# Source-row broadcasts finished before the first attention sweep, with their PSUM copies split between the Scalar and Vector engines and the prologue reordered

A Trainium2 kernel in raw Bass, reviewed for correctness before it was run.

## The reference

~~~python
import numpy as np
import jax
import jax.numpy as jnp
def _softmax(x, axis=-1):
    return jax.nn.softmax(x, axis=axis)
def _gelu(x):
    return jax.nn.gelu(x, approximate=True)
def _silu(x):
    return jax.nn.silu(x)
def _sigmoid(x):
    return jax.nn.sigmoid(x)
def _layernorm(x, axis=-1, eps=1e-05):
    m = jnp.mean(x, axis=axis, keepdims=True)
    v = jnp.var(x, axis=axis, keepdims=True)
    return (x - m) / jnp.sqrt(v + eps)
def _scatter_add(tgt, idx, src, axis=0):
    return tgt.at[idx].add(src)
def _segment_sum(src, seg, n):
    return jax.ops.segment_sum(src, seg, n)
kernel_name = 'mk_adj_ffn_d1_adj_r2_a7df5e'
def setup_inputs(seed: int=0):
    np.random.seed(seed)
    _w = jnp.asarray
    def _rec_inputs():
        import jax
        import jax.numpy as jnp
        _gk = jax.random.key(seed)
        x = -0.000929 + 1 * jax.random.normal(jax.random.fold_in(_gk, 1), (2048, 128), jnp.float32)
        _w = (1.0 + jnp.arange(2048, dtype=jnp.float32)) ** (-0.5)
        _w = _w / _w.mean()
        _pij = jnp.clip(0.00195312 * _w[:, None] * _w[None, :], 0.0, 1.0)
        _a = jax.random.uniform(jax.random.fold_in(_gk, 2), (2048, 2048)) < _pij
        _a = jnp.logical_or(_a, jnp.eye(2048, dtype=bool))
        _af = _a.astype(jnp.float32)
        adj = _af
        return (x, adj)
    x, adj = _rec_inputs()
    def _L0_gnn_setup():
        import jax, jax.numpy as jnp
        import numpy as np
        ALPHA = 0.2
        NEG_INF = -9000000000000000.0
        LN_EPS = 1e-05
        N = 2048
        IN_F = 128
        OUT_F = 128
        HEADS = 4
        HEAD_DIM = OUT_F // HEADS
        EDGE_PROB = 0.02
        key = jax.random.key(seed)
        kx, ka, kw, kav = jax.random.split(key, 4)
        x = jax.random.normal(kx, (N, IN_F), dtype=jnp.float32)
        adj = jax.random.bernoulli(ka, EDGE_PROB, (N, N)).astype(jnp.float32)
        adj = jnp.maximum(adj, jnp.eye(N, dtype=jnp.float32))
        def xavier(k, shape, gain=1.414):
            fan_in, fan_out = (shape[0], shape[1])
            bound = gain * np.sqrt(6.0 / (fan_in + fan_out))
            return jax.random.uniform(k, shape, jnp.float32, -bound, bound)
        W = xavier(kw, (IN_F, OUT_F))
        a = xavier(kav, (2 * HEAD_DIM, 1))
        gamma = jnp.ones((OUT_F,), dtype=jnp.float32)
        beta = jnp.zeros((OUT_F,), dtype=jnp.float32)
        return {'x': x, 'adj': adj, 'W': W, 'a': a, 'gamma': gamma, 'beta': beta}
    _L0_gnn_all = _L0_gnn_setup()
    _L0_gnn_in = {k: v for k, v in _L0_gnn_all.items() if k in ('W', 'a', 'gamma', 'beta')}
    del _L0_gnn_all
    def _L0_ffn_setup():
        import jax, jax.numpy as jnp
        import numpy as np
        D_MODEL = 128
        N_EXPERTS = 16
        HIDDEN = 256
        SCALE = 0.02
        key = jax.random.key(seed)
        ks = jax.random.split(key, 5)
        x = jax.random.normal(ks[0], (4, 4096, D_MODEL), dtype=jnp.float32)
        gate_w = jax.random.normal(ks[1], (D_MODEL, N_EXPERTS), dtype=jnp.float32) * SCALE
        gate_b = jnp.zeros((N_EXPERTS,), dtype=jnp.float32)
        w1 = jax.random.normal(ks[2], (N_EXPERTS, D_MODEL, HIDDEN), dtype=jnp.float32) * SCALE
        w2 = jax.random.normal(ks[3], (N_EXPERTS, D_MODEL, HIDDEN), dtype=jnp.float32) * SCALE
        w3 = jax.random.normal(ks[4], (N_EXPERTS, HIDDEN, D_MODEL), dtype=jnp.float32) * SCALE
        return {'x': x, 'gate_w': gate_w, 'gate_b': gate_b, 'w1': w1, 'w2': w2, 'w3': w3}
    _L0_ffn_all = _L0_ffn_setup()
    _L0_ffn_in = {k: v for k, v in _L0_ffn_all.items() if k in ('gate_w', 'gate_b', 'w1', 'w2', 'w3')}
    del _L0_ffn_all
    return {'x': x, 'adj': adj, 'L0_gnn_W': _L0_gnn_in['W'], 'L0_gnn_a': _L0_gnn_in['a'], 'L0_gnn_gamma': _L0_gnn_in['gamma'], 'L0_gnn_beta': _L0_gnn_in['beta'], 'L0_ffn_gate_w': _L0_ffn_in['gate_w'], 'L0_ffn_gate_b': _L0_ffn_in['gate_b'], 'L0_ffn_w1': _L0_ffn_in['w1'], 'L0_ffn_w2': _L0_ffn_in['w2'], 'L0_ffn_w3': _L0_ffn_in['w3']}
def reference(x, adj, L0_gnn_W, L0_gnn_a, L0_gnn_gamma, L0_gnn_beta, L0_ffn_gate_w, L0_ffn_gate_b, L0_ffn_w1, L0_ffn_w2, L0_ffn_w3):
    import jax
    import jax.numpy as jnp
    def _L0_gnn_ref(x, adj, W, a, gamma, beta):
        import jax, jax.numpy as jnp
        import numpy as np
        ALPHA = 0.2
        NEG_INF = -9000000000000000.0
        LN_EPS = 1e-05
        N = 2048
        IN_F = 128
        OUT_F = 128
        HEADS = 4
        HEAD_DIM = OUT_F // HEADS
        EDGE_PROB = 0.02
        n = x.shape[0]
        head_dim = a.shape[0] // 2
        heads = W.shape[1] // head_dim
        h = (x @ W).reshape(n, heads, head_dim)
        src = jnp.einsum('nhd,d->nh', h, a[:head_dim, 0])
        dst = jnp.einsum('nhd,d->nh', h, a[head_dim:, 0])
        e = src[:, :, None] + dst.T[None, :, :]
        e = jnp.where(e > 0, e, ALPHA * e)
        mask = adj[:, None, :] > 0
        e = jnp.where(mask, e, NEG_INF)
        attn = jax.nn.softmax(e, axis=-1)
        out = jnp.einsum('nhm,mhd->nhd', attn, h)
        out = out.reshape(n, heads * head_dim)
        mu = jnp.mean(out, axis=-1, keepdims=True)
        var = jnp.var(out, axis=-1, keepdims=True)
        out = (out - mu) / jnp.sqrt(var + LN_EPS) * gamma + beta
        return out
    def _L0_ffn_ref(x, gate_w, gate_b, w1, w2, w3):
        import jax, jax.numpy as jnp
        import numpy as np
        D_MODEL = 128
        N_EXPERTS = 16
        HIDDEN = 256
        SCALE = 0.02
        n_experts = w1.shape[0]
        logits = jnp.einsum('bsd,de->bse', x, gate_w) + gate_b
        probs = jax.nn.softmax(logits, axis=-1)
        top_probs, top_idx = jax.lax.top_k(probs, 2)
        top_probs = top_probs / jnp.sum(top_probs, axis=-1, keepdims=True)
        dispatch = jnp.sum(jax.nn.one_hot(top_idx, n_experts, dtype=x.dtype) * top_probs[..., None], axis=-2)
        h1 = jnp.einsum('bsd,edh->bseh', x, w1)
        h2 = jnp.einsum('bsd,edh->bseh', x, w2)
        hidden = jax.nn.silu(h1) * h2
        expert_out = jnp.einsum('bseh,eho->bseo', hidden, w3)
        return jnp.einsum('bseo,bse->bso', expert_out, dispatch)
    x = x + _L0_gnn_ref(_layernorm(x, axis=-1), adj, L0_gnn_W, L0_gnn_a, L0_gnn_gamma, L0_gnn_beta)
    x = x + _L0_ffn_ref(_layernorm(x, axis=-1)[None], L0_ffn_gate_w, L0_ffn_gate_b, L0_ffn_w1, L0_ffn_w2, L0_ffn_w3)[0]
    return x
_drawn_inputs = setup_inputs
def setup_inputs(seed=0):
    import zlib
    import numpy as np
    out = dict(_drawn_inputs(seed))
    spreads = {'L0_gnn_gamma': (1.0, 0.2), 'L0_gnn_beta': (0.0, 0.1), 'L0_ffn_gate_b': (0.0, 0.8)}
    factors = {'L0_ffn_gate_w': 8.0, 'L0_ffn_w1': 8.0, 'L0_ffn_w2': 8.0, 'L0_ffn_w3': 8.0}
    for name, (base, spread) in spreads.items():
        noise = np.random.default_rng([zlib.crc32(name.encode()), seed]).standard_normal(out[name].shape)
        drawn = base * np.exp(spread * noise) if base else spread * noise
        out[name] = jnp.asarray(drawn.astype(out[name].dtype))
    for name, factor in factors.items():
        out[name] = (out[name] * factor).astype(out[name].dtype)
    return out
~~~

## The kernel before

This version passed the check below.

Parts that the change does not touch are left out, as marked.

~~~python
from contextlib import ExitStack
import concourse.bass as bass
from concourse import mybir
F32 = mybir.dt.float32
BF16 = mybir.dt.bfloat16
I32 = mybir.dt.int32
ALU = mybir.AluOpType
ACT = mybir.ActivationFunctionType
AX = mybir.AxisListType
P = 128
EPS = 1e-5
SHIFT = 60.0
STEEP = 1e20
BIG = 3.0e38
class Chain:
    def __init__(self, engine, sem):
        self.engine, self.sem, self.n = engine, sem, 0
    def post(self, instruction):
        self.n += 1
        instruction.then_inc(self.sem, 1)
    def wait(self):
        self.engine.wait_ge(self.sem, self.n)
# ... lines 23 to 25 left out
RING = 8
class Tile:
# ... lines 28 to 37 left out
    def within(self, total):
        return not self.known() or 0 <= self.count() < total
def wait_from_first(engine, sem, value):
    if not isinstance(value, int) or value > 0:
        engine.wait_ge(sem, value)
def build(nc, x, adj, w, a, gamma, beta, gate_w, gate_b, w1, w2, w3, out):
    N, D = x.shape
    T = N // P
    HD = a.shape[0] // 2
    H = w.shape[1] // HD
    E, _, F = w1.shape
    C1 = HD + 1
    C2 = 2 * C1
    BLK = 2
    BT = T // BLK
    BW = BT * P
    Q = -(-(2 * T + E - 1) // RING) * RING
    REGION = N + P
    ROW = D + 2
    ADJ = 3
    RS, RZ = 4, 8
    ON_DVE = [[3, 7, 11, 15], []]
    ON_ACT = [[n for n in range(T) if n not in ON_DVE[blk]] for blk in range(BLK)]
    FC = F // P
# ... lines 62 to 65 left out
    TR_AT, LOGITS_AT, RANKS_AT = 43, 47, 54
    CHOOSE_AT, SLOTS_AT = 49, 57
    XN2T_AT, ROWS2_AT, WEIGHTS_AT = [47, 48], 46, 55
    xg = nc.dram_tensor("slots", (E * REGION, ROW), F32, kind="Internal").ap()
    yg = nc.dram_tensor("expert_rows", (2 * N, D), F32, kind="Internal").ap()
# ... lines 71 to 74 left out
    with ctx:
        def sb(name, shape, dt=F32):
            return ctx.enter_context(nc.sbuf_tensor(name, shape, dt))
        def sem(name):
            return ctx.enter_context(nc.semaphore(name))
        R1 = sb("R1", [P, 8192])
        srcb = sb("srcb", [P, H, BLK, BW])
        maskT = sb("maskT", [P, BLK, T, BW], BF16)
        feat = sb("feat", [P, H, T, 3, C2], BF16)
        ring = sb("ring", [P, 4096])
        S0 = sb("S0", [P, T, H, C1])
        HW = D + 2 * H
        S1 = sb("S1", [P, BT * H * C2 + T * HW])
        def adj_slot(tile):
            return tile % ADJ if tile < BT else (2 if tile % 2 == 0 else 0)
        adj_t = [R1[:, 0:N], R1[:, N:2 * N], R1[:, 6144:6144 + N]]
        mask_t = [R1[:, 4096 + 1024 * r:5120 + 1024 * r].bitcast(BF16) for r in range(2)]
        w12 = R1[:, :].rearrange("p (e f) -> p e f", e=E)
        step_t = [ring[:, 512 * r:512 * (r + 1)].bitcast(BF16) for r in range(RS)]
        z_t = [place[:, 2048 + 512 * r:2048 + 512 * (r + 1)].bitcast(BF16) for place in (ring, R1) for r in range(4)]
        x_sb = S1[:, 0:T * D].rearrange("p (t d) -> p t d", t=T)
        hh = S1[:, BT * H * C2:BT * H * C2 + T * HW].rearrange("p (t c) -> p t c", t=T)
        s0_flat = S0[:, :, :, :].rearrange("p t h c -> p (t h c)")
# ... lines 98 to 101 left out
        half = [maskT[:, b, :, :].rearrange("p t n -> p (t n)").bitcast(F32) for b in range(BLK)]
        xn = half[1][:, 0:T * D].rearrange("p (t d) -> p t d", t=T)
        xnT = half[1][:, 2048:4096]
        w_src = half[1][:, 4096:4096 + H * P].rearrange("p (h c) -> p h c", h=H)
        wT = half[1][:, 4096 + H * P:4096 + (H + 1) * P]
        ones_f = half[1][:, 4096 + (H + 1) * P:4096 + (H + 2) * P]
        w3_all = half[1][:, 0:4096]
# ... lines 109 to 114 left out
        row_k = [[S1[:, 2112 * b + BT * ROW * k:2112 * b + BT * ROW * (k + 1)].rearrange("p (t c) -> p t c", t=BT)
                  for k in range(2)] for b in range(BLK)]
        flat = srcb[:, :, :, :].rearrange("p h b n -> p (h b n)")
        xgT_t = [flat[:, P * r:P * (r + 1)] for r in range(4)]
        y_t = [flat[:, 512 + P * r:512 + P * (r + 1)] for r in range(4)]
# ... lines 120 to 124 left out
        w_ext = sb("w_ext", [P, HW])
        a_blk = sb("a_blk", [P, 2 * H])
        ident = sb("ident", [P, P])
        ident_b = sb("ident_b", [P, P], BF16)
# ... lines 129 to 162 left out
        banks = ctx.enter_context(nc.psum_tensor("banks", [P, 8, 512], F32))
        P8 = [banks[:, k, :] for k in range(8)]
        s_xld, s_wld, s_ald, s_gld = sem("x_loaded"), sem("w_loaded"), sem("a_loaded"), sem("gb_loaded")
        s_ablk = sem("a_blk_zeroed")
        s_adj = [sem(f"adj_loaded{r}") for r in range(ADJ)]
        s_const = sem("constants_built")
        s_pool = sem("pool_steps")
        s_dve = sem("dve_steps")
        s_var = sem("variance_ready")
        s_rstd = sem("rstd_ready")
        s_xn = sem("xn_ready")
        s_tr = sem("transposes_done")
        s_xnT = sem("xnT_ready")
        s_wT = sem("wT_psum")
        s_wTs = sem("wT_sbuf")
        s_wa = sem("wa_psum")
        s_wext = sem("w_ext_ready")
        s_h = sem("h_psum")
        s_hs = sem("h_sbuf")
        s_src = sem("src_psum")
        s_srcs = sem("src_sbuf")
        s_dloc = sem("dloc_ready")
        s_dmax = sem("dmax_ready")
        s_dn = sem("exp_inputs_ready")
        s_exp = sem("exps_ready")
        s_f = sem("features_ready")
        s_part = sem("feature_parts_copied")
        s_cut = sem("first_heads_cut")
        s_cut2 = sem("last_heads_cut")
        s_num = sem("numerators_ready")
        s_norm = sem("attention_normalised")
        s_x1 = sem("x1_ready")
        s_mask = sem("mask_made")
        s_mtr = sem("mask_transposed")
        s_mT = sem("maskT_written")
        s_s0 = sem("s0_psum")
        s_s0f = sem("s0_evacuated")
        s_step = sem("step_made")
# ... lines 201 to 250 left out
        slot_i = sb("slot_i", [P, BLK, 2, BT], I32)
        eid_f = sb("eid_f", [1, Q])
        eid = sb("eid", [1, 4 + Q + 4], I32)
        at_f = sb("at_f", [1, Q])
        live = sb("live", [1, Q])
        place = sb("place", [1, Q], I32)
        off_e = sb("off_e", [1, E])
        pad_f = sb("pad_f", [1, E])
        pad_at = sb("pad_at", [1, E], I32)
        block = ctx.enter_context(nc.Block())
        def parts_of(h):
            return [feat[:, h, :, k, :] for k in range(3)], f_pair[h // 2][:, h % 2, :, :, :]
        def times_columns(engine, h):
            _, f = parts_of(h)
            return engine.tensor_tensor(f[:, :, :, 0:HD],
                                        hh[:, :, HD * h:HD * (h + 1)].unsqueeze(2).to_broadcast([P, T, 2, HD]),
                                        f[:, :, :, HD:C1].to_broadcast([P, T, 2, HD]), ALU.mult)
        def joined(f):
            return f.rearrange("p t b c -> p t (b c)")
        def sums_at(t):
            return S0[:, t, :, :] if isinstance(t, int) else S0[:, bass.ds(t, 1), :, :].rearrange("p a h c -> p (a h) c")
        def numerators(engine, chain, blk):
            of = slice(BT * blk, BT * (blk + 1))
            sums = S0[:, of, :, :]
            s1B = s1[blk][:, :, :, 0:C1].rearrange("p h t c -> p t h c")
            s1D = s1[blk][:, :, :, C1:C2].rearrange("p h t c -> p t h c")
            chain.post(engine.tensor_tensor(sums, sums, s1D, ALU.subtract))
            chain.post(engine.tensor_tensor(s1B, s1B, eA[:, of, :].unsqueeze(3).to_broadcast([P, BT, H, C1]), ALU.mult))
            chain.wait()
            chain.run(engine.tensor_tensor(sums, sums, eC[:, of, :].unsqueeze(3).to_broadcast([P, BT, H, C1]), ALU.mult))
            engine.tensor_tensor(sums, sums, s1B, ALU.add).then_inc(s_num, 1)
        def residual(engine, chain, blk):
            chain.run(engine.tensor_tensor(normed, normed, gam[:, :].unsqueeze(1).to_broadcast([P, BT, D]), ALU.mult))
            of = slice(BT * blk, BT * (blk + 1))
            engine.tensor_tensor(x1[:, of, :], normed, x_again[:, of, :], ALU.add).then_inc(s_x1, 1)
        def over_tiles(engine, step):
            for c in range(RING):
                step(Tile(0, c))
            with engine.Fori(1, Q // RING) as k:
                for c in range(RING):
                    step(Tile(k, c))
# ... lines 292 to 294 left out
        def _(sp):
            sp.dma_start(x_sb, x_v).then_inc(s_xld, 16)
            sp.dma_start(w_ext[:, 0:D], w).then_inc(s_wld, 16)
            for tile in range(BT):
# ... lines 299 to 327 left out
            def load_tile(tile):
                at = place[0:1, tile.c:tile.c + 1] if tile.known() else place[0:1, bass.ds(tile.count(), 1)]
                at = sp.value_load(at, min_val=0, max_val=E * REGION - P)
                if not tile.known():
# ... lines 332 to 349 left out
        def _(pool):
            g = nc.gpsimd
            chain = Chain(pool, s_pool)
            g.memset(a_blk[:, :], 0.0).then_inc(s_ablk, 1)
            for tile, value in ((ident, 0.0), (neg_half, -0.5), (ones_f, 1.0), (before, 1.0), (ones_b, 1.0),
                                (pad_rows, 0.0), (lt_e, 1.0)):
# ... lines 356 to 364 left out
            for tile, step, count, first in ((first_e, -1, E, E), (k128, P, T, 0), (qtile, 1, Q, 0),
                                             (region, REGION, E, 0), (e_row, 1, E, 0)):
                chain.post(g.iota(tile[:], pattern=[[step, count]], base=first, channel_multiplier=0,
                                  allow_small_or_imprecise_dtypes=True))
            chain.post(g.iota(goes_to[:], pattern=[[1, 2], [2 * P, T]], base=0, channel_multiplier=2))
            chain.post(g.iota(pad_rows[:, D:D + 1].bitcast(I32), pattern=[[0, 1]], base=2 * N, channel_multiplier=0))
            chain.run(g.memset(eid[:], 0))
            def root(k, width):
                pool.wait_ge(s_var, k)
                g.tensor_tensor(rstd[:, 0:width], vare[:, 0:width], neg_half[:, 0:width], ALU.pow).then_inc(s_rstd, 1)
            root(1, T)
            pool.wait_ge(s_dloc, 1)
# ... lines 377 to 386 left out
            def scatter(blk, k):
                pool.wait_ge(s_slot, blk + 1)
                if k == 0:
                    pool.wait_ge(s_xn, T + BT * (blk + 1))
                    pool.wait_ge(s_rowA, blk + 1)
                    pool.wait_ge(s_wt, 2 * blk + 1)
                else:
                    pool.wait_ge(s_rowB, blk + 1)
                    pool.wait_ge(s_rowC, blk + 1)
# ... lines 396 to 427 left out
        def _(act):
            s = nc.scalar
            act.wait_ge(s_ablk, 1)
            for h in range(H):
                for side in range(2):
                    act.dma_start(a_blk[HD * h:HD * (h + 1), side * H + h:side * H + h + 1],
                                  a[HD * side:HD * (side + 1), :]).then_inc(s_ald, 16)
            for dst, src in ((gam, gamma), (bet, beta), (gb, gate_b)):
                act.dma_start(dst[:], src.partition_broadcast(P)).then_inc(s_gld, 16)
            act.dma_start(gw[:], gate_w).then_inc(s_gld, 16)
            def write_maskT(tile):
                k = tile if isinstance(tile, int) else tile[0]
                for b in range(2):
                    if isinstance(tile, int):
                        act.wait_ge(s_mtr, 2 * tile + b + 1)
                        to = maskT[:, tile // BT, 8 * b:8 * (b + 1), P * (tile % BT):P * (tile % BT + 1)]
                    else:
                        h, r = tile
                        act.wait_ge(s_mtr, h * 4 + (2 * (BT + r) + b + 1))
                        to = maskT[:, 1, 8 * b:8 * (b + 1), bass.ds(h * (2 * P) + P * r, P)]
                    s.copy(to, P8[6 + b].bitcast(BF16).rearrange("p (j i) -> p j i", i=P)).then_inc(s_mT, 1)
            def write_src(n):
                h, c = divmod(n, 4)
                act.wait_ge(s_src, n + 1)
                s.copy(srcb[:, h, c // 2, 512 * (c % 2):512 * (c % 2) + 512],
                       P8[n if n < 4 else 4 + n % 2][:, :]).then_inc(s_srcs, 1)
            def copy_part(h, k):
                part, f = parts_of(h)
                act.wait_ge(s_f, 2 * h + k + 1)
                s.copy(part[k], joined(f)).then_inc(s_part, 1)
            write_maskT(0)
            write_maskT(1)
            for g in range(4):
                act.wait_ge(s_tr, g + 1)
                s.copy(xnT[:, 512 * g:512 * (g + 1)], P8[g][:, :]).then_inc(s_xnT, 1)
            write_maskT(2)
            write_maskT(3)
            for n in range(4):
                write_src(n)
            for pair in range(2):
                for b, exponent in enumerate((dnB, dnD)):
                    act.wait_ge(s_dn, 2)
                    s.activation(f_pair[pair][:, :, :, b, HD].rearrange("p h t -> p t h"),
                                 exponent[:, :, 2 * pair:2 * pair + 2], ACT.Exp).then_inc(s_exp, 1)
            write_maskT(4)
            copy_part(0, 0)
            act.wait_ge(s_dn, 4)
            s.activation(eA[:], tmn[:], ACT.Exp).then_inc(s_exp, 1)
            s.activation(eC[:], tmn2[:], ACT.Exp).then_inc(s_exp, 1)
            write_maskT(5)
            copy_part(0, 1)
            write_maskT(6)
            write_maskT(7)
            def step(blk, h, j):
                known = isinstance(h, int)
                on, u0 = ON_ACT[blk], (h + blk * H) * T
                before_it = ON_ACT[blk] if blk == 0 or (known and h > 0) else ON_ACT[blk - 1]
                if j >= RS:
                    act.wait_ge(s_z, u0 + (T + on[j - RS] + 1))
                elif not known or blk > 0 or h > 0:
                    act.wait_ge(s_z, u0 + (before_it[len(before_it) - RS + j] + 1))
                if known:
                    s.activation(step_t[j % RS], srcb[:, h, blk, :], ACT.Sigmoid, bias=dsteep[:, h, on[j]:on[j] + 1],
                                 scale=STEEP).then_inc(s_step, 1)
                else:
                    act.sem_inc(s_turn, 1)
                    s.activation(step_t[j % RS], srcb[:, bass.ds(h, 1), blk, :].rearrange("p a n -> p (a n)"),
                                 ACT.Sigmoid, bias=dsteep[:, bass.ds(h, 1), on[j]], scale=STEEP).then_inc(s_step, 1)
            act.wait_ge(s_srcs, 4)
            for j in range(len(ON_ACT[0])):
                step(0, 0, j)
                if j < 2:
                    copy_part(1, j)
                if 1 <= j < 7:
                    write_src(2 * j + 2)
                    write_src(2 * j + 3)
                if j == 9:
                    act.wait_ge(s_src, 4 * H)
                    write_maskT(BT)
            act.wait_ge(s_srcs, 4 * H)
            with act.Fori(1, H) as h:
                for j in range(len(ON_ACT[0])):
                    step(0, h, j)
                    if j == 2:
                        write_maskT((h + -1, 1))
                    if j == 9:
                        write_maskT((h, 0))
            write_maskT(T - 1)
            def write_xn2T(blk, g):
                act.wait_ge(s_tr, 4 + 2 * blk + g + 1)
                s.copy(xn2T[:, 512 * g:512 * (g + 1)], P8[6 + g][:, :]).then_inc(s_xnT, 1)
            def second_rows(blk):
                act.wait_ge(s_xn, T + BT * (blk + 1))
                s.copy(row_k[blk][1][:, :, 0:D], row_k[blk][0][:, :, 0:D]).then_inc(s_rowB, 1)
            def weights(blk):
                act.wait_ge(s_dm, blk + 1)
                for k in range(2):
                    s.activation(row_k[blk][k][:, :, D + 1], gap[:], ACT.Sigmoid, scale=1.0 - 2 * k).then_inc(s_wt, 1)
# ... lines 526 to 537 left out
            def expert_step(tile):
                p = tile + -1
                if p.within(Q):
                    act.wait_ge(s_hp, p.count(1))
                    wait_from_first(act, s_hid, p.count(-1))
                    s.activation(silu_t[p.c % 2], P8[2 + p.c % 2][:, 0:F], ACT.Silu).then_inc(s_si, 1)
                p = tile + -2
                if p.within(Q):
                    act.wait_ge(s_t2, p.count(1))
                    wait_from_first(act, s_y, p.count(-1))
                    s.copy(hidT_t[p.c % 2], P8[4 + p.c % 2][:, 0:F]).then_inc(s_hT, 1)
            over_tiles(act, expert_step)
        @block.vector
        def _(dve):
# ... lines 552 to 557 left out
            def variance(n):
# ... lines 559 to 567 left out
                v.scalar_tensor_tensor(vare[:, 0:n], st1[:, 0:n], 0.25, st2[:, 0:n], ALU.mult, ALU.add).then_inc(s_var, 1)
            def normalised(rows_out, rows_in, t):
                return v.tensor_scalar(rows_out[:, t, :], rows_in[:, t, :], mean[:, t:t + 1], rstd[:, t:t + 1],
                                       ALU.subtract, ALU.mult)
            def mask(tile):
                if isinstance(tile, int):
                    slot, r = adj_slot(tile), tile % 2
                    loads = len([t for t in range(tile + 1) if adj_slot(t) == slot])
                    dve.wait_ge(s_adj[slot], 16 * loads)
                    if tile >= 2:
                        dve.wait_ge(s_mtr, 2 * tile - 2)
                else:
                    h, r = tile
                    slot = adj_slot(BT + r)
# ... lines 582 to 594 left out
                part, f = parts_of(h)
                dve.wait_ge(s_f, 2 * h + 1)
                dve.wait_ge(s_part, 2 * h + 1)
                v.tensor_tensor(joined(f), joined(f), part[0], ALU.subtract).then_inc(s_f, 1)
            def third_part(h):
                part, f = parts_of(h)
                dve.wait_ge(s_f, 2 * h + 2)
                dve.wait_ge(s_part, 2 * h + 2)
                v.tensor_tensor(part[2], joined(f), part[1], ALU.subtract).then_inc(s_cut, 1)
            dve.sem_inc(s_s0f, 2)
            dve.sem_inc(s_z, T)
            dve.wait_ge(s_xld, 16)
            stats(x_sb)
            variance(T)
            dve.wait_ge(s_wT, 1)
            v.tensor_copy(wT, P8[4][:, 0:P]).then_inc(s_wTs, 1)
            mask(0)
            dve.wait_ge(s_wa, 1)
            run(v.tensor_copy(w_ext[:, D:HW], P8[5][:, 0:2 * H]))
            for h in range(H):
                v.tensor_scalar(w_src[:, h, :], ones_f, w_ext[:, D + h:D + h + 1], None, ALU.mult).then_inc(s_wext, 1)
            mask(1)
            dve.wait_ge(s_rstd, 1)
            for t in range(T):
                normalised(xn, x_sb, t).then_inc(s_xn, 1)
            mask(2)
            for g in range(3):
                copy_h(g)
            mask(3)
            for g in range(3, 6):
                copy_h(g)
            dve.wait_ge(s_hs, 6)
            src, dst = hh[:, :, D:D + H], hh[:, :, D + H:HW]
            v.tensor_reduce(dloc[:], dst.rearrange("p t h -> p h t"), AX.X, ALU.max).then_inc(s_dloc, 1)
            post(v.tensor_scalar(ndst[:].rearrange("p h t -> p t h"), dst, -1.0, None, ALU.mult))
            post(v.tensor_scalar(dsteep[:].rearrange("p h t -> p t h"), dst, STEEP, None, ALU.mult))
            dve.wait_ge(s_dmax, 1)
            dmax_b = dmax[:, :].unsqueeze(1).to_broadcast([P, T, H])
            post(v.tensor_tensor(dn[:], dst, dmax_b, ALU.subtract))
            post(v.tensor_tensor(tt[:], src, dmax_b, ALU.add))
            chain.wait()
            dve.wait_ge(s_xn, T)
            v.tensor_scalar(dnD[:], dn[:], 0.2, SHIFT, ALU.mult, ALU.add).then_inc(s_dn, 1)
            v.tensor_scalar(dnB[:], dn[:], SHIFT, None, ALU.add).then_inc(s_dn, 1)
            v.tensor_scalar(tmn[:], tt[:], 0.8, 0.0, ALU.mult, ALU.min).then_inc(s_dn, 1)
            v.tensor_scalar(tmn2[:], tt[:], -0.8, 0.0, ALU.mult, ALU.min).then_inc(s_dn, 1)
            mask(4)
            dve.wait_ge(s_exp, 2)
            features(0)
            mask(5)
            second_part(0)
            mask(6)
            third_part(0)
            mask(7)
            def z1(blk, h, n):
                known = isinstance(h, int)
                u = h * T + (blk * H * T + n)
                dve.wait_ge(s_zu, u + 1)
                z0 = maskT[:, blk, n, :]
                if n in ON_DVE[blk]:
                    src_row = srcb[:, h, blk, :] if known else \
                        srcb[:, bass.ds(h, 1), blk, :].rearrange("p a n -> p (a n)")
                    nd = ndst[:, h, n:n + 1] if known else ndst[:, bass.ds(h, 1), n]
                    v.scalar_tensor_tensor(z_t[n % RZ], src_row, nd, z0, ALU.is_gt, ALU.mult).then_inc(s_z, 1)
                else:
                    j = ON_ACT[blk].index(n)
                    dve.wait_ge(s_step, h * len(ON_ACT[blk]) + (blk * H * len(ON_ACT[0]) + j + 1))
                    v.tensor_tensor(z_t[n % RZ], step_t[j % RS], z0, ALU.mult).then_inc(s_z, 1)
            def s1_sum(blk, h):
                for b in range(4):
                    dve.wait_ge(s_zu, (h + blk * H) * T + (RZ + T))
                    to = s1[blk][:, h, 2 * b:2 * b + 2, :] if isinstance(h, int) else \
                        s1[blk][:, bass.ds(h, 1), 2 * b:2 * b + 2, :].rearrange("p a i c -> p (a i) c")
                    v.tensor_reduce(to, P8[b][:, 0:6 * C2].rearrange("p (i k c) -> p i c k", i=2, k=3),
                                    AX.X, ALU.add).then_inc(s_acc, 1)
            def s0_sum(tile, r):
                dve.wait_ge(s_s0, tile + 1)
                v.tensor_reduce(sums_at(tile), P8[4 + r][:, 0:3 * H * C1].rearrange("p (h k c) -> p h c k", h=H, k=3),
                                AX.X, ALU.add).then_inc(s_s0f, 1)
            dve.wait_ge(s_srcs, 4)
            dve.wait_ge(s_mT, 2 * BT)
            dve.wait_ge(s_exp, 4)
            for n in range(T):
                z1(0, 0, n)
                if n == 0:
                    features(1)
                if n == 1:
                    second_part(1)
                if n == 2:
                    third_part(1)
                if n == 5:
                    dve.wait_ge(s_xn, T)
                    mask(BT)
                if n == 10:
                    mask(BT + 1)
            dve.wait_ge(s_srcs, 4 * H)
            dve.wait_ge(s_cut2, 2)
            with dve.Fori(1, H) as h:
                for n in range(T):
                    z1(0, h, n)
                    if n == 2:
                        s1_sum(0, h + -1)
                    if n == 5:
                        mask((h, 0))
                    if n == 6:
                        s0_sum(h * 2 + -2, 0)
                    if n == 10:
                        mask((h, 1))
                    if n == T - 1:
                        s0_sum(h * 2 + -1, 1)
            def per_head(column):
                return column.to_broadcast([P, BT, H, HD])
            def ratios(blk):
# ... lines 708 to 712 left out
            def normalise_attention(blk, tiles):
                dve.wait_ge(s_rstd, 2 + 2 * blk)
                for t in tiles:
                    post(normalised(normed, gat, t))
                chain.wait()
                if tiles[-1] == BT - 1:
# ... lines 719 to 721 left out
            def normalise_rows(blk, tiles):
                dve.wait_ge(s_rstd, 3 + 2 * blk)
                for t in tiles:
                    normalised(row_k[blk][0][:, :, 0:D], x1_of(blk), t).then_inc(s_xn, 1)
            def destinations(blk):
                of = slice(BT * blk, BT * (blk + 1))
# ... lines 728 to 761 left out
            for n in range(H * T):
                h, jt = divmod(n, T)
                z1(1, h, jt)
                if jt == 2:
                    s1_sum(0 if h == 0 else 1, (h - 1) % H)
                if n in S0_AT:
                    tile = 6 + S0_AT.index(n)
# ... lines 769 to 863 left out
                    dve.wait_ge(s_y, p.count(1))
                    wait_from_first(dve, s_yst[p.c % 4], p.round(4) * 16)
                    v.tensor_scalar(y_t[p.c % 4], P8[6 + p.c % 2][:, 0:D], xg_t[p.c % RING][:, D + 1:D + 2], None,
                                    ALU.mult).then_inc(s_ys, 1)
            over_tiles(dve, expert_step)
            n = T // 4
            for g in range(4):
                part = slice(n * g, n * (g + 1))
                dve.wait_ge(s_gath[g], 16)
                run(v.tensor_tensor(tmp[:, part, :], y_pair[:, part, 0:D], y_pair[:, part, D:2 * D], ALU.add))
                v.tensor_tensor(tmp[:, part, :], tmp[:, part, :], x1[:, part, :], ALU.add).then_inc(s_fin, 1)
        @block.tensor
        def _(pe):
            mm, tp = nc.tensor.matmul, nc.tensor.transpose
            pe.wait_ge(s_wld, 16)
            pe.wait_ge(s_const, 1)
            tp(P8[4][:, 0:P], w_ext[:, 0:D], ident[:]).then_inc(s_wT, 1)
            pe.wait_ge(s_wTs, 1)
            pe.wait_ge(s_ald, 16 * 2 * H)
            mm(P8[5][:, 0:2 * H], wT, a_blk[:], start=True, stop=True).then_inc(s_wa, 1)
            def transpose_mask(tile):
                for b in range(2):
                    if isinstance(tile, int):
                        r = tile % 2
                        pe.wait_ge(s_mask, tile + 1)
                        if tile > 0:
                            pe.wait_ge(s_mT, 2 * tile - 1 + b)
                    else:
                        h, r = tile
                        pe.wait_ge(s_mask, h * 2 + (BT + r + 1))
                        pe.wait_ge(s_mT, h * 4 + (2 * (BT + r) - 1 + b))
                    for j in range(8):
                        last = tp(P8[6 + b][:, 64 * j:64 * (j + 1)].bitcast(BF16),
                                  mask_t[r][:, P * (8 * b + j):P * (8 * b + j + 1)], ident_b[:])
                    last.then_inc(s_mtr, 1)
            def h_products(g):
                if g >= 2:
                    pe.wait_ge(s_hs, g - 1)
                for t in range(3 * g, min(3 * g + 3, T)):
                    last = mm(P8[4 + g % 2][:, HW * (t - 3 * g):HW * (t - 3 * g + 1)], xnT[:, P * t:P * (t + 1)],
                              w_ext[:, :], start=True, stop=True)
                last.then_inc(s_h, 1)
            def src_product(n):
                h, c = divmod(n, 4)
                if n >= 6:
                    pe.wait_ge(s_srcs, n - 1)
                mm(P8[n if n < 4 else 4 + n % 2][:, :], w_src[:, h, :], xnT[:, 512 * c:512 * (c + 1)],
                   start=True, stop=True).then_inc(s_src, 1)
            def s0_products(tile, r, j_tiles):
                if j_tiles[0] == 0:
                    pe.wait_ge(s_s0f, tile + 1)
                blk = tile // BT if isinstance(tile, int) else 0
                rows = slice(P * (tile % BT), P * (tile % BT + 1)) if isinstance(tile, int) else bass.ds(tile * P, P)
                for j in j_tiles:
                    last = mm(P8[4 + r][:, 0:3 * H * C1], maskT[:, blk, j, rows],
                              feat[:, :, j, :, C1:C2], start=(j == 0), stop=(j == T - 1))
                if j_tiles[-1] == T - 1:
                    last.then_inc(s_s0, 1)
            def pair(k):
                return range(2 * k, 2 * k + 2)
            def z1_products(blk, h, n):
                u = h * T + (blk * H * T + n)
                pe.wait_ge(s_z, u + (T + 1))
                known = isinstance(h, int)
                moving = feat[:, h, n, :, :].rearrange("p k c -> p (k c)") if known else \
                    feat[:, bass.ds(h, 1), n, :, :].rearrange("p a k c -> p (a k c)")
                for i in range(BT):
                    b = i // 2
                    if n == 0 and i % 2 == 0 and not (known and blk == h == 0):
                        pe.wait_ge(s_acc, (h + blk * H) * 4 + (b - 3))
                    last = mm(P8[b][:, 3 * C2 * (i % 2):3 * C2 * (i % 2 + 1)], z_t[n % RZ][:, P * i:P * (i + 1)],
                              moving, start=(n == 0 and i % 2 == 0), stop=(n == T - 1), skip_group_check=True)
                last.then_inc(s_zu, 1)
            pe.sem_inc(s_zu, RZ)
            transpose_mask(0)
            transpose_mask(1)
            for g in range(4):
                pe.wait_ge(s_xn, 4 * (g + 1))
                for t in range(4):
                    last = tp(P8[g][:, P * t:P * (t + 1)], xn[:, 4 * g + t, :], ident[:])
                last.then_inc(s_tr, 1)
            transpose_mask(2)
            pe.wait_ge(s_xnT, 4)
            pe.wait_ge(s_wext, H)
            for g in range(4):
                h_products(g)
            transpose_mask(3)
            for g in range(4, 6):
                h_products(g)
            for n in range(4):
                src_product(n)
            for tile in range(4, BT):
                transpose_mask(tile)
            pe.wait_ge(s_srcs, 4)
            pe.wait_ge(s_hs, 6)
            pe.wait_ge(s_cut, 1)
            for n in range(T):
                z1_products(0, 0, n)
                if n < 6:
                    src_product(4 + 2 * n)
                    src_product(5 + 2 * n)
                if n == 6:
                    transpose_mask(BT)
                if n == 12:
                    transpose_mask(BT + 1)
            pe.wait_ge(s_srcs, 4 * H)
            pe.wait_ge(s_cut, 2)
            with pe.Fori(1, H) as h:
                pe.wait_ge(s_cut2, 2)
                s0_products(h * 2 + -2, 0, range(T))
                for n in range(T):
                    z1_products(0, h, n)
                    if n < 8:
                        s0_products(h * 2 + -1, 1, pair(n))
                    if n == 0:
                        transpose_mask((h, 0))
                    if n == 6:
                        transpose_mask((h, 1))
            def transpose_rows(blk, g):
                pe.wait_ge(s_xn, T + BT * blk + 4 * (g + 1))
                for t in range(4):
                    last = tp(P8[6 + g][:, P * t:P * (t + 1)], row_k[blk][0][:, 4 * g + t, 0:D], ident[:])
                last.then_inc(s_tr, 1)
            def logits(blk):
                pe.wait_ge(s_xnT, 4 + 2 * (blk + 1))
                for t in range(BT):
                    last = mm(P8[6][:, E * t:E * (t + 1)], xn2T[:, P * t:P * (t + 1)], gw[:], start=True, stop=True)
                last.then_inc(s_lg, 1)
            def ranks(blk):
                pe.wait_ge(s_M, blk + 1)
                first = BT * blk
                mm(P8[7][:, 0:BT * E], before[:], Mb[:, first:first + BT, :].rearrange("p t e -> p (t e)"),
                   start=True, stop=False)
                for t in range(first + BT - 1):
                    to = max(t + 1 - first, 0)
                    last = mm(P8[7][:, E * to:BT * E].rearrange("p (t e) -> p t e", e=E), ones_b[:],
                              Mb[:, t:t + 1, :].to_broadcast([P, BT - to, E]), start=False, stop=(t == first + BT - 2))
                last.then_inc(s_rank, 1)
# ... lines 1002 to 1021 left out
            for t in range(T):
                last = mm(P8[5][:, 0:E], ones_b[:], Mb[:, t, :], start=(t == 0), stop=(t == T - 1))
            last.then_inc(s_rank, 1)
            pe.wait_ge(s_w12, 32)
# ... lines 1026 to 1028 left out
            def load_experts(tile):
                at = slice(tile.count(), tile.count(8)) if tile.known() else bass.ds(tile.count(), 8)
                pe.load(experts, eid[0:1, at])
            def expert_of(n):
                return pe.snap(experts[n], min_val=0, max_val=E - 1)
            load_experts(Tile(0, 0))
            def expert_step(tile):
# ... lines 1036 to 1041 left out
                if p.within(Q):
                    e = expert_of(3 + tile.c % 4)
                    pe.wait_ge(s_xgT, p.count(1))
                    wait_from_first(pe, s_hid, p.count(-1))
                    mm(P8[2 + p.c % 2][:, :], xgT_t[p.c % 4], R1[:, bass.ds(e * (2 * F), 2 * F)],
                       start=True, stop=True).then_inc(s_hp, 1)
                if (tile + -3).within(Q):
                    e = expert_of(1 + tile.c % 4)
# ... lines 1050 to 1059 left out
                if p.within(Q):
                    pe.wait_ge(s_hT, p.count(1))
                    wait_from_first(pe, s_ys, p.count(-1))
                    for c in range(FC):
                        last = mm(P8[6 + p.c % 2][:, 0:D], hidT_t[p.c % 2][:, P * c:P * (c + 1)],
                                  w3_all[:, bass.ds(e * (FC * D) + c * D, D)], start=(c == 0), stop=(c == FC - 1))
                    last.then_inc(s_y, 1)
            over_tiles(pe, expert_step)
_INS = ["x", "adj", "L0_gnn_W", "L0_gnn_a", "L0_gnn_gamma", "L0_gnn_beta", "L0_ffn_gate_w", "L0_ffn_gate_b",
        "L0_ffn_w1", "L0_ffn_w2", "L0_ffn_w3"]
def kernel(**inputs):
# ... lines 1071 to 1075 left out
    for name in _INS:
        array = np.ascontiguousarray(inputs[name])
        arrays[name] = array
        args.append(nc.dram_tensor(name, array.shape, F32, kind="ExternalInput").ap())
    out = nc.dram_tensor("out", inputs["x"].shape, F32, kind="ExternalOutput").ap()
# ... lines 1081 to 1084 left out
~~~

## The change

The sixteen source-row products, which ran partly inside the first head's sweep, are all produced before that sweep. They rotate over six PSUM banks, and ACT evacuates the even products while DVE evacuates the odd ones, each with its own semaphore. The prologue on PE, ACT and DVE is reordered so that normalised rows, mask tiles and the small weight product interleave with less waiting. The first sweep then contains no source-row products and no copies of them.

~~~diff
--- before.py
+++ after.py
@@ -179,9 +179,10 @@
         s_wext = sem("w_ext_ready")
         s_h = sem("h_psum")
         s_hs = sem("h_sbuf")
         s_src = sem("src_psum")
-        s_srcs = sem("src_sbuf")
+        s_srcs = sem("src_sbuf_even")
+        s_srcs2 = sem("src_sbuf_odd")
         s_dloc = sem("dloc_ready")
         s_dmax = sem("dmax_ready")
         s_dn = sem("exp_inputs_ready")
         s_exp = sem("exps_ready")
@@ -264,8 +265,13 @@
             _, f = parts_of(h)
             return engine.tensor_tensor(f[:, :, :, 0:HD],
                                         hh[:, :, HD * h:HD * (h + 1)].unsqueeze(2).to_broadcast([P, T, 2, HD]),
                                         f[:, :, :, HD:C1].to_broadcast([P, T, 2, HD]), ALU.mult)
+        def write_src(engine, copy, n):
+            h, c = divmod(n, 4)
+            engine.wait_ge(s_src, n + 1)
+            copy(srcb[:, h, c // 2, 512 * (c % 2):512 * (c % 2) + 512], P8[n % 6][:, :]
+                 ).then_inc(s_srcs2 if n % 2 else s_srcs, 1)
         def joined(f):
             return f.rearrange("p t b c -> p t (b c)")
         def sums_at(t):
             return S0[:, t, :, :] if isinstance(t, int) else S0[:, bass.ds(t, 1), :, :].rearrange("p a h c -> p (a h) c")
@@ -445,13 +451,8 @@
                         h, r = tile
                         act.wait_ge(s_mtr, h * 4 + (2 * (BT + r) + b + 1))
                         to = maskT[:, 1, 8 * b:8 * (b + 1), bass.ds(h * (2 * P) + P * r, P)]
                     s.copy(to, P8[6 + b].bitcast(BF16).rearrange("p (j i) -> p j i", i=P)).then_inc(s_mT, 1)
-            def write_src(n):
-                h, c = divmod(n, 4)
-                act.wait_ge(s_src, n + 1)
-                s.copy(srcb[:, h, c // 2, 512 * (c % 2):512 * (c % 2) + 512],
-                       P8[n if n < 4 else 4 + n % 2][:, :]).then_inc(s_srcs, 1)
             def copy_part(h, k):
                 part, f = parts_of(h)
                 act.wait_ge(s_f, 2 * h + k + 1)
                 s.copy(part[k], joined(f)).then_inc(s_part, 1)
@@ -461,24 +462,27 @@
                 act.wait_ge(s_tr, g + 1)
                 s.copy(xnT[:, 512 * g:512 * (g + 1)], P8[g][:, :]).then_inc(s_xnT, 1)
             write_maskT(2)
             write_maskT(3)
-            for n in range(4):
-                write_src(n)
+            write_maskT(4)
+            write_src(act, s.copy, 0)
             for pair in range(2):
                 for b, exponent in enumerate((dnB, dnD)):
                     act.wait_ge(s_dn, 2)
                     s.activation(f_pair[pair][:, :, :, b, HD].rearrange("p h t -> p t h"),
                                  exponent[:, :, 2 * pair:2 * pair + 2], ACT.Exp).then_inc(s_exp, 1)
-            write_maskT(4)
+            write_src(act, s.copy, 2)
+            write_maskT(5)
             copy_part(0, 0)
             act.wait_ge(s_dn, 4)
             s.activation(eA[:], tmn[:], ACT.Exp).then_inc(s_exp, 1)
             s.activation(eC[:], tmn2[:], ACT.Exp).then_inc(s_exp, 1)
-            write_maskT(5)
+            write_maskT(6)
             copy_part(0, 1)
-            write_maskT(6)
+            write_src(act, s.copy, 4)
             write_maskT(7)
+            for n in range(6, 4 * H, 2):
+                write_src(act, s.copy, n)
             def step(blk, h, j):
                 known = isinstance(h, int)
                 on, u0 = ON_ACT[blk], (h + blk * H) * T
                 before_it = ON_ACT[blk] if blk == 0 or (known and h > 0) else ON_ACT[blk - 1]
@@ -492,20 +496,17 @@
                 else:
                     act.sem_inc(s_turn, 1)
                     s.activation(step_t[j % RS], srcb[:, bass.ds(h, 1), blk, :].rearrange("p a n -> p (a n)"),
                                  ACT.Sigmoid, bias=dsteep[:, bass.ds(h, 1), on[j]], scale=STEEP).then_inc(s_step, 1)
-            act.wait_ge(s_srcs, 4)
+            act.wait_ge(s_srcs, 2 * H)
+            act.wait_ge(s_srcs2, 2 * H)
             for j in range(len(ON_ACT[0])):
                 step(0, 0, j)
                 if j < 2:
                     copy_part(1, j)
-                if 1 <= j < 7:
-                    write_src(2 * j + 2)
-                    write_src(2 * j + 3)
                 if j == 9:
                     act.wait_ge(s_src, 4 * H)
                     write_maskT(BT)
-            act.wait_ge(s_srcs, 4 * H)
             with act.Fori(1, H) as h:
                 for j in range(len(ON_ACT[0])):
                     step(0, h, j)
                     if j == 2:
@@ -608,20 +609,21 @@
             variance(T)
             dve.wait_ge(s_wT, 1)
             v.tensor_copy(wT, P8[4][:, 0:P]).then_inc(s_wTs, 1)
             mask(0)
+            mask(1)
+            dve.wait_ge(s_rstd, 1)
+            for t in range(T):
+                normalised(xn, x_sb, t).then_inc(s_xn, 1)
             dve.wait_ge(s_wa, 1)
             run(v.tensor_copy(w_ext[:, D:HW], P8[5][:, 0:2 * H]))
             for h in range(H):
                 v.tensor_scalar(w_src[:, h, :], ones_f, w_ext[:, D + h:D + h + 1], None, ALU.mult).then_inc(s_wext, 1)
-            mask(1)
-            dve.wait_ge(s_rstd, 1)
-            for t in range(T):
-                normalised(xn, x_sb, t).then_inc(s_xn, 1)
             mask(2)
+            mask(3)
             for g in range(3):
                 copy_h(g)
-            mask(3)
+            mask(4)
             for g in range(3, 6):
                 copy_h(g)
             dve.wait_ge(s_hs, 6)
             src, dst = hh[:, :, D:D + H], hh[:, :, D + H:HW]
@@ -637,16 +639,19 @@
             v.tensor_scalar(dnD[:], dn[:], 0.2, SHIFT, ALU.mult, ALU.add).then_inc(s_dn, 1)
             v.tensor_scalar(dnB[:], dn[:], SHIFT, None, ALU.add).then_inc(s_dn, 1)
             v.tensor_scalar(tmn[:], tt[:], 0.8, 0.0, ALU.mult, ALU.min).then_inc(s_dn, 1)
             v.tensor_scalar(tmn2[:], tt[:], -0.8, 0.0, ALU.mult, ALU.min).then_inc(s_dn, 1)
-            mask(4)
+            mask(5)
             dve.wait_ge(s_exp, 2)
             features(0)
-            mask(5)
+            write_src(dve, v.tensor_copy, 1)
+            mask(6)
             second_part(0)
-            mask(6)
+            write_src(dve, v.tensor_copy, 3)
+            mask(7)
             third_part(0)
-            mask(7)
+            for n in range(5, 4 * H, 2):
+                write_src(dve, v.tensor_copy, n)
             def z1(blk, h, n):
                 known = isinstance(h, int)
                 u = h * T + (blk * H * T + n)
                 dve.wait_ge(s_zu, u + 1)
@@ -670,9 +675,10 @@
             def s0_sum(tile, r):
                 dve.wait_ge(s_s0, tile + 1)
                 v.tensor_reduce(sums_at(tile), P8[4 + r][:, 0:3 * H * C1].rearrange("p (h k c) -> p h c k", h=H, k=3),
                                 AX.X, ALU.add).then_inc(s_s0f, 1)
-            dve.wait_ge(s_srcs, 4)
+            dve.wait_ge(s_srcs, 2 * H)
+            dve.wait_ge(s_srcs2, 2 * H)
             dve.wait_ge(s_mT, 2 * BT)
             dve.wait_ge(s_exp, 4)
             for n in range(T):
                 z1(0, 0, n)
@@ -686,9 +692,8 @@
                     dve.wait_ge(s_xn, T)
                     mask(BT)
                 if n == 10:
                     mask(BT + 1)
-            dve.wait_ge(s_srcs, 4 * H)
             dve.wait_ge(s_cut2, 2)
             with dve.Fori(1, H) as h:
                 for n in range(T):
                     z1(0, h, n)
@@ -877,11 +882,8 @@
             mm, tp = nc.tensor.matmul, nc.tensor.transpose
             pe.wait_ge(s_wld, 16)
             pe.wait_ge(s_const, 1)
             tp(P8[4][:, 0:P], w_ext[:, 0:D], ident[:]).then_inc(s_wT, 1)
-            pe.wait_ge(s_wTs, 1)
-            pe.wait_ge(s_ald, 16 * 2 * H)
-            mm(P8[5][:, 0:2 * H], wT, a_blk[:], start=True, stop=True).then_inc(s_wa, 1)
             def transpose_mask(tile):
                 for b in range(2):
                     if isinstance(tile, int):
                         r = tile % 2
@@ -905,10 +907,10 @@
                 last.then_inc(s_h, 1)
             def src_product(n):
                 h, c = divmod(n, 4)
                 if n >= 6:
-                    pe.wait_ge(s_srcs, n - 1)
-                mm(P8[n if n < 4 else 4 + n % 2][:, :], w_src[:, h, :], xnT[:, 512 * c:512 * (c + 1)],
+                    pe.wait_ge(s_srcs2 if n % 2 else s_srcs, (n - 6) // 2 + 1)
+                mm(P8[n % 6][:, :], w_src[:, h, :], xnT[:, 512 * c:512 * (c + 1)],
                    start=True, stop=True).then_inc(s_src, 1)
             def s0_products(tile, r, j_tiles):
                 if j_tiles[0] == 0:
                     pe.wait_ge(s_s0f, tile + 1)
@@ -941,33 +943,39 @@
                 pe.wait_ge(s_xn, 4 * (g + 1))
                 for t in range(4):
                     last = tp(P8[g][:, P * t:P * (t + 1)], xn[:, 4 * g + t, :], ident[:])
                 last.then_inc(s_tr, 1)
+            pe.wait_ge(s_wTs, 1)
+            pe.wait_ge(s_ald, 16 * 2 * H)
+            mm(P8[5][:, 0:2 * H], wT, a_blk[:], start=True, stop=True).then_inc(s_wa, 1)
             transpose_mask(2)
             pe.wait_ge(s_xnT, 4)
             pe.wait_ge(s_wext, H)
-            for g in range(4):
+            for g in range(3):
                 h_products(g)
             transpose_mask(3)
-            for g in range(4, 6):
+            for g in range(3, 6):
                 h_products(g)
+            transpose_mask(4)
             for n in range(4):
                 src_product(n)
-            for tile in range(4, BT):
-                transpose_mask(tile)
-            pe.wait_ge(s_srcs, 4)
+            transpose_mask(5)
             pe.wait_ge(s_hs, 6)
+            src_product(4)
+            transpose_mask(6)
+            src_product(5)
+            transpose_mask(7)
+            for n in range(6, 4 * H):
+                src_product(n)
+            pe.wait_ge(s_srcs, 2 * H)
+            pe.wait_ge(s_srcs2, 2 * H)
             pe.wait_ge(s_cut, 1)
             for n in range(T):
                 z1_products(0, 0, n)
-                if n < 6:
-                    src_product(4 + 2 * n)
-                    src_product(5 + 2 * n)
                 if n == 6:
                     transpose_mask(BT)
                 if n == 12:
                     transpose_mask(BT + 1)
-            pe.wait_ge(s_srcs, 4 * H)
             pe.wait_ge(s_cut, 2)
             with pe.Fori(1, H) as h:
                 pe.wait_ge(s_cut2, 2)
                 s0_products(h * 2 + -2, 0, range(T))
~~~

## The check

The check is the build for the chip, then a run in the instruction-level simulator with its race detector on. The run must end, and the outputs must be finite and agree with the reference within bounds. The ways it can end:

A. it passes
B. a data race: two accesses to the same memory (SBUF, PSUM or DRAM) that nothing orders, a PSUM bank conflict among them
C. a semaphore race: a wait that different increments can meet, or an increment or clear that is not ordered with a wait and can change what the wait sees
D. deadlock or hang: instructions wait on each other for ever, whether the build finds the cycle, the simulator stops, or the run times out
E. NaN or inf turns up in an output or on the way
F. wrong values: finite, but they differ from the reference by more than the check allows
G. a read of memory that was never written or still holds another tile's data, or an access out of bounds
H. the build refuses the kernel: no space, an operand or instruction that the hardware rules do not allow, or a check of the builder such as low-precision accumulation
I. the chip stops the program with an error

## The review, before the run

The riskiest area is the six-bank rotation of `src_product`, followed by the interlocked order of three engines in the prologue.

**Bank reuse.** Product n writes `P8[n % 6]`, so for n >= 6 it must follow the copy of n-6, which has the same parity. The wait is `(n - 6) // 2 + 1` on that parity's semaphore.
- n=6 needs copy 0, the first even one, and waits for 1. n=7 needs copy 1 and waits for 1 on the odd semaphore.
- n=10 needs copy 4 and waits for 3. n=12 needs copy 6 and waits for 4. n=15 needs copy 9, the fifth odd one, and waits for 5.

All of these are exact.

**First use of the banks.**
- Banks 0–3 held the xn transposes, read by ACT. PE has passed `pe.wait_ge(s_xnT, 4)`.
- Banks 4 and 5 held the h products. `pe.wait_ge(s_hs, 6)` stands before `src_product(4)` and `src_product(5)`.
- The moved wa product uses bank 5. DVE reads it before `s_wext`, and PE waits for `s_wext` before `h_products`.
- wT in bank 4 is closed by `s_wTs`.

**Hand-over to the sweep.** PE waits for `s_srcs` and `s_srcs2` at 2*H = 8 before `z1_products` (banks 0–3) and s0 (banks 4–5). ACT copies 0, 2, 4 and 6..14, which is eight. DVE copies 1, 3 and 5..15, which is eight. PE issues 0–3, 4, 5 and 6–15, which is sixteen.

**Semaphore ownership.** Only ACT raises `s_srcs`, only DVE raises `s_srcs2`, and only PE raises `s_src`. No wait can be met by increments from two engines. No visible wait still expects the old total of 16 on `s_srcs`.

**srcb.** Odd n is odd c, so the two writers fill disjoint 512-column halves. Both readers, the ACT steps and DVE z1, wait for both semaphores, their own included.

**Deadlock, traced.**
- DVE masks 0 and 1 and xn need only loads, `s_wT` and `s_rstd`. PE reaches the wa product after the xn transposes, whose input DVE has already issued, so DVE's `s_wa` wait is met.
- mask(3) wants `s_mtr` 4 and mask(4) wants 6, both from earlier transposes. `h_products(5)` wants `s_hs` 4, from `copy_h(3)` after mask(4).
- transpose_mask(5) wants mask(5), which follows the `s_dn` group and needs `s_mtr` 8. It also wants `s_mT` 10, from `write_maskT(4)`, which ACT does before the exps.
- ACT's `write_src` 0 and 2 need products 0–2, issued before transpose_mask(5). The exps need `s_dn` 2, which does not depend on mask(5).
- `second_part(0)` needs `copy_part(0, 0)`, after `write_maskT(5)`. mask(6) precedes it and needs only `s_mtr` 10.
- `third_part(0)` needs `copy_part(0, 1)`, after `write_maskT(6)`, hence transpose_mask(6), hence mask(6). mask(7) needs `s_mtr` 12.
- The tail copies alternate with PE and always find a same-parity copy six products back.

No cycle appears.

**Overlaid memory.** xn, xnT, w_src, wT and ones_f lie in block 1 of maskT. The first write there is `write_maskT(BT)`, still behind `act.wait_ge(s_src, 4 * H)`. The `s_xn` wait before `s_dn` is kept, so x_sb is finished with before later work. mask_t reuse is held by `s_mtr`.

**Lost implicit order.** DVE now runs mask(1) and xn before `s_wa`. It has already waited for `s_wT`, which follows `s_const`, and xn waits for `s_rstd`. w_src still follows `run(...)` of the w_ext copy.

**Numerics and legality.** The copies are fp32 to fp32 from PSUM on engines that may read it, and each product fills one bank of 512 columns. The values do not change. One more semaphore is a small addition against the 256 on the core, of which some are reserved.

**Least trust.** Left-out lines could alias srcb rows for heads 1–3, which are now written before the first sweep, or could wait on `s_srcs`. Nothing shown suggests either: the visible reuse of `flat` belongs to the expert phase.

A 0.87, B 0.04, C 0.02, D 0.03, E 0.005, F 0.015, G 0.01, H 0.005, I 0.005

Forecast: A.

## The result

The version passed the check.

## Which parts matter

Each of these was run through the same check:

- the change without its part at lines 690 to 910 (from `dve.wait_ge(s_srcs, 4 * H)`) of the kernel before: failed with a data race ("PsumBankConflict: PSUM bank conflict (core 0): PE WRITE(banks) and the earlier DVE READ(banks) both use PSUM bank 5, partitions 0-31, and nothing orders them: the earlier instruction is DVE instruction #43 and engine PE is only synchronized with DVE instructions through #42. Two engines may not access one 2048-byte PSUM bank within the same 32-partition quadrant at the same time, reads included and whether or not their bytes overlap (here partitions 0-127 on DVE and 0-127 on PE): the bank is one single-ported RAM per partition and the hardware does not a")
- the change without its part at lines 945 to 969 (from `transpose_mask(2)`) of the kernel before: deadlocked ("DeadlockException: Deadlock detected! / simulate(): machine quiescent with 25 timeline(s) still parked — deadlock: /   core 0 I-1340: parked on SemWait { wait: SyncWait { sync_type: semaphore, id: 118, ant_name: Some("wa_psum"), wait_mode: sem_ge_imm, wait_value: Some(1), wait_reg: None }, receive_overhead_ns: 7 }")

## Why

**The wa product, moved on two engines.** PE's code order is now: wT transpose, transpose_mask(0) and (1), the xn transposes behind `pe.wait_ge(s_xn, 4 * (g + 1))`, then the wa product into bank 5 with `.then_inc(s_wa, 1)`. DVE's code order is mask(0), mask(1), sixteen `normalised(xn, x_sb, t)`, and only then `dve.wait_ge(s_wa, 1)`. Everything PE needs from DVE before the product therefore precedes DVE's wait. With DVE's old order, mask(1) would stand behind the `s_wa` wait. PE would stop at transpose_mask(1), ahead of the product, and neither could move (not run).

Both runs with a part left out break this move.
- Without lines 690 to 910, the early product stays and the new one is present too, so `s_wa` is raised early. DVE passes its wait on the first product and reads bank 5, while PE issues the second into bank 5. The message says PE is synchronized with DVE "only" through #42 and the read is #43. This fits `s_xn` covering the last normalised row and the next DVE instruction being the copy into `w_ext`. Left-out lines prevent counting #43 itself, but the visible code has no other unordered bank 5 pair that PE could reach. The old `src_product` would stop at n = 6, waiting for `s_srcs` 5 when only even copies 0, 2 and 4 can have landed.
- Without lines 945 to 969, neither place holds the product. Nothing raises `s_wa`, and the report names "wa_psum" with wait value 1, which is the DVE wait.

**Six banks, two copiers.** Product n waits for copy n-6 through `(n - 6) // 2 + 1` on its own parity's semaphore. n = 6 waits for 1 even copy; n = 15 waits for 5 odd copies, the fifth being copy 9. Parity survives the step of six, so one engine owns every copy that a wait counts. A single shared semaphore would let a fast engine's copies stand in for the slow one's (not run).

**Banks before the sweep.** `pe.wait_ge(s_hs, 6)` precedes `src_product(4)`, so DVE has left banks 4 and 5. Eight even and eight odd copies meet `pe.wait_ge(s_srcs, 2 * H)` and `pe.wait_ge(s_srcs2, 2 * H)` before `z1_products` takes banks 0–3. The first `z1_products` also waits for `s_z` at T + 1, which needs DVE's first z1 on top of the T added at the start, and that z1 follows DVE's own waits for both counts. So the visible code would keep this order even without PE's odd wait (not run).

**srcb.** ACT and DVE each wait for both counts, their own included. Even n fills the lower 512 columns and odd n the upper, so the writers never overlap.

**The mask interlock.** PE issues transpose_mask(4), products 0–3, transpose_mask(5), product 4, transpose_mask(6), product 5, transpose_mask(7). ACT's copies 0, 2, 4 and DVE's 1, 3, 5 each wait for a product that PE can reach without anything that stands behind that copy in its own engine's visible code. For example, DVE's copy 3 needs `s_src` 4, which PE raises before transpose_mask(5), while mask(7), which stands behind that copy, is not needed until transpose_mask(7).

**Not settled.** Both runs leave out more than the wa move but fail at it, so they test nothing beyond it. The new `src_product` waits, the removed sweep-end waits and the interlock rest on the full version passing and on the count above.

## On a chip

No chip run is shown. The Trainium skill's page "PSUM — Partial Sum Buffer" says that two engines on different banks run clean while one bank and quadrant shared at once raises a collision error, so the split copies rest on the semaphore counts above. Whether the new order saves time is shown by nothing here.

## The review in hindsight

The forecast was right. The deciding step for the move was "PE reaches the wa product after the xn transposes, whose input DVE has already issued, so DVE's `s_wa` wait is met", the place that both part-runs broke when only half of the move was present. The review also closed the bank 5 question from the other side: "DVE reads it before `s_wext`, and PE waits for `s_wext` before `h_products`".

The exact rotation counts, such as n=15 waiting for 5, and the eight-and-eight tally left no loose wait in the visible code. Its least-trust note concerned left-out lines that might still use `s_srcs` or alias srcb; the pass shows no fault there. No real flaw stands out.

## What to carry to other kernels

When a produce-and-wait pair is moved within two engines' programs, check that the old place is gone, that the new place exists, and that everything the producer's engine needs from the consumer's engine up to that point precedes the consumer's wait. Here a leftover copy of the producer gave a PSUM bank conflict, and a missing one gave a deadlock. When evacuation of rotating PSUM banks is split between engines, give each engine its own semaphore and count each reuse wait against that engine's copies alone.
